# A change to a kernel

A Trainium2 kernel in Tile. Each change is traced through the code before it is run; then its result is given, and at the end why.

## The kernel

This version passes the check below. Parts that the changes do not touch are left out, as marked.

~~~python
from contextlib import ExitStack
import concourse.bass as bass
import concourse.tile as tile
from concourse import mybir
from concourse._compat import with_exitstack
from concourse.masks import make_identity
F32 = mybir.dt.float32
BF16 = mybir.dt.bfloat16
F16 = mybir.dt.float16
I32 = mybir.dt.int32
AF = mybir.ActivationFunctionType
OP = mybir.AluOpType
AX = mybir.AxisListType
P = 128
ALPHA = 0.2
EPS = 1e-5
TILES = 35
GT = 5
PITCH = 36
CHUNK = 15
RUN = 72
KC = 5
def bcast(ap, parts=P):
    return bass.AP(tensor=ap.tensor, offset=ap.offset, ap=[[0, parts], *[list(x) for x in ap.ap]])
@with_exitstack
def kernel_body(ctx: ExitStack, tc: tile.TileContext, x, src, dst, w_heads, b_heads, a_heads,
# ... lines 27 to 29 left out
    N, F = x.shape
    E = src.shape[0]
    H, D = b_heads.shape
    HD = H * D
    R1 = HD + H
    R2 = F + 1
    NE = w1.shape[0]
    KF = F // P
    KH = HD // P
    NB = -(-N // P)
    LAST = N - (NB - 1) * P
    EP = 125
    EC = E // EP
    assert EP * EC == E
    CAP = TILES * P
    PIT = PITCH * P
    SLOTS = NB * PIT + E + RUN
    W = CHUNK * KC
    SEGS = EC // W
    assert SEGS * W == EC and 2 * NB <= P and RUN <= (PITCH - TILES) * P
    CB = 7
    assert NB % CB == 0
    tiles = [TILES] * NB
    mean_tiles = (E - N) * LAST // N + LAST
    tiles[NB - 1] = min(TILES, -(-(mean_tiles + 256) // (P * GT)) * GT)
    RBL = 3
    NCH = -(-NB // RBL)
    ZROW = NB * P
    dram = ctx.enter_context(tc.tile_pool(name="dram", bufs=1, space=bass.MemoryType.DRAM))
    srt = dram.tile([2 * SLOTS, 1], F16, name="srt")
    srow = dram.tile([NB * PIT], BF16, name="srow")
    tab1 = dram.tile([NB * P + 1, R1], F32, name="tab1")
# ... lines 62 to 76 stand in the diff
    nc.gpsimd.iota(iota_e, pattern=[[1, NE]], base=0, channel_multiplier=0, allow_small_or_imprecise_dtypes=True)
    zero = const.tile([1, R1], F32, name="zero")
    nc.vector.memset(zero, 0.0)
    nc.sync.dma_start(tab1[ZROW:, :], zero)
    nc.sync.dma_start(tab2[ZROW:, :], zero[:, :R2])
    dst_idx = [const.tile([P, RBL * PITCH], I32, name=f"dst_idx{c}") for c in range(NCH)]
    sloc = [const.tile([P, RBL * PITCH], F32, name=f"sloc{c}") for c in range(NCH)]
    over_i = const.tile([1, 1], I32, name="over_i")
    s1 = const.tile([P, NB, H], F32, name="s1")
    s2 = const.tile([P, NB, 1], F32, name="s2")
    sel1 = const.tile([P, NB, 3, H], BF16, name="sel1")
    sel2 = const.tile([P, NB, 3, 1], BF16, name="sel2")
    def pieces(pool, to, of, k):
        left = pool.tile([P, NB, k], F32, name=f"left{k}")
        nc.vector.tensor_copy(to[:, :, 0, :], of)
        nc.vector.tensor_sub(left, of, to[:, :, 0, :])
        nc.vector.tensor_copy(to[:, :, 1, :], left)
# ... lines 94 to 99 stand in the diff
    nc.sync.dma_start(src_i, src.rearrange("(p c) -> p c", p=EP))
    dst_i = sp.tile([EP, EC], I32, name="dst_i")
    nc.scalar.dma_start(dst_i, dst.rearrange("(p c) -> p c", p=EP))
    none = sp.tile([P, NB * PITCH], F16, name="none")
    nc.gpsimd.memset(none, 0.0)
    for i in range(2):
        nc.sync.dma_start(srt[i * SLOTS:i * SLOTS + NB * PIT, :].rearrange("(p c) k -> p (c k)", p=P), none)
    block_no = sp.tile([EP, NB, W], F16, name="block_no")
    nc.gpsimd.iota(block_no, pattern=[[1, NB], [0, W]], base=0, channel_multiplier=0,
                   allow_small_or_imprecise_dtypes=True)
    place_no = sp.tile([EP, RUN, W], F16, name="place_no")
    nc.gpsimd.iota(place_no, pattern=[[1, RUN], [0, W]], base=0, channel_multiplier=0,
                   allow_small_or_imprecise_dtypes=True)
    before = sp.tile([P, P], F16, name="before")
    nc.vector.tensor_scalar(before, iota_n, iota_p, None, op0=OP.is_gt)
    eye = sp.tile([P, P], F16, name="eye")
    nc.vector.tensor_copy(eye, ident)
    ones = sp.tile([P, P], F32, name="ones")
    nc.vector.memset(ones, 1.0)
    tmp = sp.tile([EP, EC], I32, name="tmp")
    tmp2 = sp.tile([EP, EC], I32, name="tmp2")
    dig = sp.tile([EP, EC], F16, name="dig")
    nc.vector.tensor_single_scalar(tmp, src_i, 7, op=OP.logical_shift_right)
    nc.vector.tensor_copy(dig, tmp)
    kept = sp.tile([EP, 2, EC], F16, name="kept")
    nc.vector.tensor_scalar(tmp, src_i, P - 1, 3, op0=OP.bitwise_and, op1=OP.logical_shift_left)
    nc.vector.tensor_single_scalar(tmp2, dst_i, 10, op=OP.logical_shift_right)
    nc.vector.scalar_tensor_tensor(kept[:, 0, :], tmp, 8.0, tmp2, op0=OP.add, op1=OP.add)
# ... lines 128 to 133 left out
    for d in range(1, CHUNK):
        same = sw.tile([EP, SEGS, CHUNK - 1, KC], F16, name="same")
        nc.vector.tensor_tensor(same[:, :, d - 1:, :], digs[:, :, d:, :], digs[:, :, :CHUNK - d, :], op=OP.is_equal)
# ... lines 137 to 139 left out
    nc.vector.tensor_single_scalar(start, iota_p, float(NB), op=OP.is_ge)
    nc.vector.tensor_scalar_mul(start, start, float(SLOTS - NB * PIT))
    nc.vector.scalar_tensor_tensor(start, iota_p, float(PIT), start, op0=OP.mult, op1=OP.add)
# ... lines 143 to 145 left out
    def batches(n, of):
        return [(i, min(i + of, n)) for i in range(0, n, of)]
    for g in range(SEGS):
        cols = slice(g * W, (g + 1) * W)
        here = sw.tile([EP, NB, W], F16, name="here", bufs=1)
        for lo, hi in batches(NB, 25):
            nc.vector.tensor_tensor(here[:, lo:hi], dig[:, None, cols].to_broadcast([EP, hi - lo, W]),
                                    block_no[:, lo:hi], op=OP.is_equal)
        up_ps = bank("ps", "up_ps")
# ... lines 155 to 161 left out
        pos = bank("pt", "pos")
        for lo, hi in batches(NB, 10):
            mine = sw.tile([EP, 10, W], F16, name="mine", bufs=3)
            nc.vector.tensor_mul(
                mine[:, :hi - lo].rearrange("p b (j k) -> p b j k", j=CHUNK),
                here[:, lo:hi].rearrange("p b (j k) -> p b j k", j=CHUNK),
                up[:EP, lo:hi, None, :].to_broadcast([EP, hi - lo, CHUNK, KC]))
            for b in range(lo, hi):
                nc.tensor.matmul(pos[:EP, :W], eye[:EP, :EP], mine[:, b - lo, :], start=(b == 0), stop=(b == NB - 1))
        place = sw.tile([EP, W], F16, name="place")
        nc.vector.tensor_add(place, pos[:EP, :W], left[:, cols])
        slot = sw.tile([EP, RUN, W], F16, name="slot")
        for r0, r1 in batches(RUN, 36):
            nc.vector.tensor_tensor(slot[:, r0:r1], place[:, None, :].to_broadcast([EP, r1 - r0, W]),
                                    place_no[:, r0:r1], op=OP.is_equal)
        what = sw.tile([EP, B2, W], F16, name="what")
        for i in range(2):
            for lo, hi in batches(NB, 25):
                nc.vector.tensor_mul(what[:, i * NB + lo:i * NB + hi], here[:, lo:hi],
                                     kept[:, i, None, cols].to_broadcast([EP, hi - lo, W]))
        c0 = g * KC
        nc.vector.tensor_tensor_scan(end[:B2, 1 + c0:1 + c0 + KC], count[:B2, c0:c0 + KC], count[:B2, c0:c0 + KC],
                                     initial=end[:B2, c0:c0 + 1], op0=OP.add, op1=OP.max)
        to = sw.tile([P, KC], I32, name="to")
        nc.vector.tensor_copy(to[:B2], end[:B2, c0:c0 + KC])
        for k in range(KC):
            run_ps = bank("acc", "run_ps")
# ... lines 189 to 191 left out
            run = sw.tile([P, RUN], F16, name="run", bufs=4)
            nc.scalar.copy(run[:B2], run_ps[:B2, :RUN])
            nc.gpsimd.indirect_dma_start(
                out=srt, out_offset=bass.IndirectOffsetOnAxis(ap=to[:B2, k:k + 1], axis=0),
                in_=run[:B2], in_offset=None)
    most = sp.tile([P, 2], F32, name="most")
    nc.vector.tensor_reduce(most[:NB, :1], count[:NB], axis=AX.X, op=OP.max)
# ... lines 199 to 201 left out
    nc.vector.tensor_single_scalar(room, iota_p, float(NB - 1), op=OP.is_ge)
    nc.vector.tensor_scalar(room, room, float((tiles[NB - 1] - TILES) * P), float(CAP), op0=OP.mult, op1=OP.add)
    nc.vector.tensor_tensor(most[:NB, 1:], most[:NB, 1:], room[:NB], op=OP.is_gt)
    over_ps = bank("pt", "over_ps")
    nc.tensor.matmul(over_ps[:, :2], ones[:NB, :], most[:NB, :], start=True, stop=True)
    over = sp.tile([P, 1], F32, name="over")
    nc.vector.tensor_reduce(over, over_ps[:, :2], axis=AX.X, op=OP.max)
# ... lines 209 to 211 left out
    nc.vector.tensor_scalar(good, over, -1.0, 1.0, op0=OP.mult, op1=OP.add)
    with ExitStack() as hs:
        hp = hs.enter_context(tc.tile_pool(name="h_c", bufs=1))
        hw = hs.enter_context(tc.tile_pool(name="h_w", bufs=2))
        C1 = HD + 2 * H
        wt = hp.tile([P, KF, C1], F32, name="wt")
        nc.scalar.dma_start(wt[:, :, :HD], w_heads.rearrange("(k p) n -> p k n", p=P))
        bias = hp.tile([P, C1], F32, name="bias")
        nc.scalar.dma_start(bias[:, :HD], bcast(b_heads.rearrange("h d -> (h d)")))
        pr = hp.tile([P, H, D], F32, name="pr")
        for i, part in enumerate((a_heads[:, D:], a_heads[:, :D])):
            av = hp.tile([P, H, D], F32, name=f"a_{i}")
            nc.scalar.dma_start(av, bcast(part))
            to = slice(HD + i * H, HD + (i + 1) * H)
            for of in [wt[:, k, :] for k in range(KF)] + [bias]:
                nc.vector.tensor_mul(pr, of[:, :HD].rearrange("p (h d) -> p h d", h=H), av)
                nc.vector.tensor_reduce(of[:, to], pr, axis=AX.X, op=OP.add)
# ... lines 229 to 231 left out
        nc.vector.tensor_copy(rest, bias[:1, :])
# ... lines 233 to 239 left out
        for c0 in range(0, NB, CB):
            xc = hw.tile([P, CB, F], F32, name="xc")
            full = min(CB, N // P - c0)
            if full < CB:
                nc.gpsimd.memset(xc[:, full, :], 0.0)
                nc.sync.dma_start(xc[:LAST, full, :], x[(NB - 1) * P:, :])
            nc.sync.dma_start(xc[:, :full, :], x[c0 * P:(c0 + full) * P, :].rearrange("(b p) f -> p b f", p=P))
            st = hw.tile([P, CB, nc.vector.BN_STATS_DIM], F32, name="st")
            mv = hw.tile([P, CB, 2], F32, name="mv")
            for i in range(CB):
                nc.vector.bn_stats(st[:, i, :], xc[:, i, :])
# ... lines 251 to 256 left out
            nc.vector.scalar_tensor_tensor(shift, mv[:, :, 0], -1.0, rstd, op0=OP.mult, op1=OP.mult)
            for i in range(CB):
                b = c0 + i
                xn = hw.tile([P, F], F32, name="xn")
                nc.scalar.activation(xn, xc[:, i, :], AF.Identity, scale=rstd[:, i:i + 1], bias=shift[:, i:i + 1])
                pt = bank("pt", "pt")
                for k in range(KF):
                    nc.tensor.transpose(pt[:, k * P:(k + 1) * P], xn[:, k * P:(k + 1) * P], ident)
                xt = hw.tile([P, KF, P], F32, name="xt")
                nc.scalar.copy(xt.rearrange("p k n -> p (k n)"), pt[:, :F])
                ph = bank("acc", "ph")
                pk = bank("ps", "pk")
                nc.tensor.matmul(ph, ones3, b3[:, :HD], start=True, stop=False)
                for k in range(KF):
                    nc.tensor.matmul(ph, xt[:, k, :], wt[:, k, :HD], start=False, stop=(k == KF - 1))
                nc.tensor.matmul(pk[:, :2 * H], ones3, b3[:, HD:], start=True, stop=False)
                for k in range(KF):
                    nc.tensor.matmul(pk[:, :2 * H], xt[:, k, :], wt[:, k, HD:], start=False, stop=(k == KF - 1))
                row = hw.tile([P, R1], F32, name="row")
                nc.scalar.copy(row[:, :HD], ph)
                nc.scalar.copy(row[:, HD:], pk[:, :H])
                nc.scalar.copy(s1[:, b, :], pk[:, H:2 * H])
                nc.sync.dma_start(tab1[b * P:(b + 1) * P, :], row)
        nc.sync.dma_start(ssrc1.rearrange("(b p) h -> p b h", p=P), s1)
        pieces(hp, sel1, s1, H)
    for c in range(NCH):
        n = min(RBL, NB - c * RBL) * PITCH
        t0 = c * RBL * PIT
        got = sw.tile([P, 2, P], F16, name="got")
        for i in range(2):
            nc.sync.dma_start(got[:n, i, :], srt[i * SLOTS + t0:i * SLOTS + t0 + n * P, :].rearrange(
                "(t p) k -> t (p k)", p=P))
        num = sw.tile([P, P], I32, name="num")
        nc.vector.tensor_scalar_mul(num[:n], got[:n, 0, :], good[:n])
        own = sw.tile([P, P], I32, name="own")
        nc.vector.tensor_single_scalar(own[:n], num[:n], 3, op=OP.logical_shift_right)
        lf = sw.tile([P, P], F32, name="lf")
        nc.vector.tensor_scalar_add(lf[:n], own[:n], -1.0)
        lb = sw.tile([P, P], BF16, name="lb")
        nc.vector.tensor_copy(lb[:n], lf[:n])
        nc.sync.dma_start(srow[t0:t0 + n * P].rearrange("(t p) -> t p", p=P), lb[:n])
        nc.vector.tensor_single_scalar(num[:n], num[:n], 7, op=OP.bitwise_and)
        df = sw.tile([P, P], F32, name="df")
        nc.vector.scalar_tensor_tensor(df[:n], num[:n], 1024.0, got[:n, 1, :], op0=OP.mult, op1=OP.add)
        void = sw.tile([P, P], F32, name="void")
        nc.vector.tensor_single_scalar(void[:n], lf[:n], 0.0, op=OP.is_lt)
        nc.vector.scalar_tensor_tensor(df[:n], void[:n], float(2 * ZROW), df[:n], op0=OP.mult, op1=OP.add)
        nc.vector.tensor_scalar_min(df[:n], df[:n], float(ZROW))
        pe = bank("pt", "pe")
        nc.tensor.transpose(pe[:, :n], df[:n, :], ident[:n, :n])
        nc.tensor.transpose(pe[:, P:P + n], lf[:n, :], ident[:n, :n])
        nc.vector.tensor_copy(dst_idx[c][:, :n], pe[:, :n])
# ... lines 309 to 386 stand in the diff
        gd = es.enter_context(tc.tile_pool(name=f"any_d{layer}", bufs=1, space=bass.MemoryType.DRAM))
        gc = es.enter_context(tc.tile_pool(name=f"any_c{layer}", bufs=1))
        gw = es.enter_context(tc.tile_pool(name=f"any_w{layer}", bufs=1))
        sums = gd.tile([rows + P, width], F32, name=f"sums{layer}")
        zeros = gc.tile([P, width], F32, name="zeros")
        nc.vector.memset(zeros, 0.0)
        for b in range(NB + 1):
            nc.sync.dma_start(sums[b * P:(b + 1) * P, :], zeros)
        lower = gc.tile([P, P], F32, name="lower")
        nc.vector.tensor_scalar(lower, iota_n, iota_p, None, op0=OP.is_lt)
        with tc.For_i(0, EC, 1) as i:
            si = gw.tile([EP, 1], I32, name="si")
            nc.sync.dma_start(si, src.rearrange("(p c) -> p c", p=EP)[:, bass.ds(i, 1)])
            di = gw.tile([EP, 1], I32, name="di")
            nc.sync.dma_start(di, dst.rearrange("(p c) -> p c", p=EP)[:, bass.ds(i, 1)])
            gt = gw.tile([EP, row], F32, name="gt_any")
            nc.gpsimd.indirect_dma_start(out=gt, out_offset=None, in_=table,
                                         in_offset=bass.IndirectOffsetOnAxis(ap=di, axis=0))
            sg = gw.tile([EP, k], F32, name="sg")
            nc.gpsimd.indirect_dma_start(out=sg, out_offset=None, in_=ssrc,
                                         in_offset=bass.IndirectOffsetOnAxis(ap=si, axis=0))
            nc.vector.tensor_add(sg, sg, gt[:, width:])
            ee = gw.tile([EP, k], F32, name="ee_any")
            edge_weights(gw, ee, sg)
            hv = gt[:, :width].rearrange("p (h d) -> p h d", h=k)
            nc.vector.tensor_mul(hv, hv, ee[:, :, None].to_broadcast([EP, k, width // k]))
# ... lines 413 to 416 left out
            pt = bank("pt", "pt_any")
            nc.tensor.transpose(pt[:, :EP], wide, ident[:EP, :EP])
            same = gw.tile([EP, EP], F32, name="same")
            nc.vector.tensor_scalar(same, pt[:EP, :EP], sf, None, op0=OP.is_equal)
# ... lines 421 to 423 left out
            nc.vector.tensor_reduce(many, prev, axis=AX.X, op=OP.max)
            to = gw.tile([EP, 1], F32, name="to")
            nc.vector.tensor_scalar(to, iota_p[:EP], float(rows), sf, op0=OP.add, op1=OP.subtract)
            nc.vector.scalar_tensor_tensor(to, to, many, sf, op0=OP.mult, op1=OP.add)
            ti = gw.tile([EP, 1], I32, name="ti")
            nc.vector.tensor_copy(ti, to)
            acc = bank("acc", "acc_any")
            nc.tensor.matmul(acc[:EP, :width], same, gt[:, :width], start=True, stop=True)
            old = gw.tile([EP, width], F32, name="old")
            nc.gpsimd.indirect_dma_start(out=old, out_offset=None, in_=sums,
                                         in_offset=bass.IndirectOffsetOnAxis(ap=ti, axis=0))
            nc.vector.tensor_add(old, old, acc[:EP, :width])
            nc.gpsimd.indirect_dma_start(out=sums, out_offset=bass.IndirectOffsetOnAxis(ap=ti, axis=0),
                                         in_=old, in_offset=None)
        return sums
    def middle(ms):
        mc = ms.enter_context(tc.tile_pool(name="mid_c", bufs=1))
        mw = ms.enter_context(tc.tile_pool(name="mid_w", bufs=2))
        C2 = F + 2
        gam = mc.tile([P, KH], F32, name="gam")
        bet = mc.tile([P, KH], F32, name="bet")
        with nc.allow_non_contiguous_dma(reason="a column of 128 features"):
            nc.scalar.dma_start(gam, g_heads.rearrange("h d -> (h d)").rearrange("(k p) -> p k", p=P))
            nc.scalar.dma_start(bet, beta_heads.rearrange("h d -> (h d)").rearrange("(k p) -> p k", p=P))
        wo = mc.tile([P, KH, C2], F32, name="wo")
        nc.scalar.dma_start(wo[:, :, :F], w_out.rearrange("(k p) n -> p k n", p=P))
        bo = mc.tile([P, C2], F32, name="bo")
        nc.scalar.dma_start(bo[:, :F], bcast(b_out))
        ao = mc.tile([P, 2, F], F32, name="ao")
        nc.scalar.dma_start(ao, bcast(a_out.rearrange("(s f) -> s f", s=2)))
        pr = mc.tile([P, F], F32, name="pr_m")
        for i in range(2):
            for of in [wo[:, k, :] for k in range(KH)] + [bo]:
                nc.vector.scalar_tensor_tensor(pr, of[:, :F], 1.0, ao[:, 1 - i, :], op0=OP.mult, op1=OP.mult,
# ... lines 458 to 464 stand in the diff
        def block_done(b, acc):
            av = acc.rearrange("p (h d) -> p h d", h=H)
            mean = mw.tile([P, H], F32, name="mean")
            nc.vector.tensor_reduce(mean, av, axis=AX.X, op=OP.add)
            nc.vector.tensor_scalar_mul(mean, mean, 1.0 / D)
            hc = mw.tile([P, H, D], F32, name="hc")
# ... lines 471 to 486 stand in the diff
                nc.scalar.activation(ht[:, k, :], pt[:, k * P:(k + 1) * P], AF.Relu, scale=gam[:, k:k + 1],
# ... lines 488 to 497 stand in the diff
            nc.vector.tensor_copy(s2[:, b, :], row[:, R2:])
        return block_done
    def tail(ts):
        BB = 4
        tp = ts.enter_context(tc.tile_pool(name="tok_c", bufs=1))
        tw = ts.enter_context(tc.tile_pool(name="tok_w", bufs=2))
        gam2 = tp.tile([P, F], F32, name="gam2")
        nc.scalar.dma_start(gam2, bcast(g_out))
        bet2 = tp.tile([P, F], F32, name="bet2")
        nc.scalar.dma_start(bet2, bcast(beta_out))
        rws = tp.tile([P, KF, NE], F32, name="rws")
        nc.scalar.dma_start(rws, router.rearrange("(k p) e -> p k e", p=P))
        w1s = tp.tile([P, NE, KF, F], F32, name="w1s")
        nc.scalar.dma_start(w1s, w1.rearrange("e (k p) n -> p e k n", p=P))
        b1s = tp.tile([P, NE, KF], F32, name="b1s")
        nc.scalar.dma_start(b1s, b1)
        b2s = tp.tile([NE, F], F32, name="b2s")
        nc.scalar.dma_start(b2s, b2)
        w2s = tp.tile([P, NE, KF, F], F32, name="w2s")
        for e in range(NE):
            nc.scalar.dma_start(w2s[:, e], w2[e].rearrange("(k p) n -> p k n", p=P))
        def load_x(c0):
            xq = tw.tile([P, BB, F], F32, name="xq", bufs=3)
            nb = min(BB, NB - c0)
            full = min(nb, N // P - c0)
            if full < nb:
                nc.vector.memset(xq[:, full, :], 0.0)
                nc.sync.dma_start(xq[:LAST, full, :], x[(NB - 1) * P:, :])
# ... lines 526 to 532 stand in the diff
            nc.vector.bn_aggr(m2, s6)
# ... lines 534 to 542 stand in the diff
            c0 = b - i
            nb = min(BB, NB - c0)
            if i == 0:
# ... lines 546 to 579 stand in the diff
                return tw.tile([P, BB, *dims], F32, name=name)[:, :nb]
            iota_b = iota_e[:, None, :].to_broadcast([P, nb, NE])
            red = scratch("red")
            nc.vector.tensor_reduce(red, logits, axis=AX.X, op=OP.max)
# ... lines 584 to 589 stand in the diff
            tops = []
            for i in range(2):
                top = scratch(f"top{i}")
                nc.vector.tensor_reduce(top, prob, axis=AX.X, op=OP.max)
                eq = scratch(f"eq{i}", NE)
                nc.vector.tensor_tensor(eq, prob, over_experts(top), op=OP.is_equal)
                nc.vector.scalar_tensor_tensor(eq, eq, -float(NE), iota_b, op0=OP.mult, op1=OP.add)
                lowest = scratch(f"lowest{i}")
                nc.vector.tensor_reduce(lowest, eq, axis=AX.X, op=OP.min)
                nc.vector.tensor_scalar_add(lowest, lowest, float(NE))
                one = scratch(f"one{i}", NE)
                nc.vector.tensor_tensor(one, iota_b, over_experts(lowest), op=OP.is_equal)
# ... lines 602 to 607 stand in the diff
            nc.vector.reciprocal(red, red)
# ... lines 609 to 674 stand in the diff
                nc.sync.dma_start(ssrc2.rearrange("(b p) h -> p b h", p=P), s2)
            sums = every_edge(es, 2, tab2, ssrc2, 1, F)
            done, more = tail(es)
            bw = es.enter_context(tc.tile_pool(name="back2", bufs=2))
# ... lines 679 to 685 stand in the diff
    import concourse.bacc as bacc
    from concourse.bass_utils import run_bass_kernel_spmd
    a = {k: np.asarray(v) for k, v in inputs.items()}
    H, D, F = a["L0_gnn_W_heads"].shape
    NE = a["L0_ffn_b1"].shape[0]
    laid = {
        "x": a["x"],
        "src": a["src"],
        "dst": a["dst"],
        "w_heads": a["L0_gnn_W_heads"].transpose(2, 0, 1).reshape(F, H * D),
        "b_heads": a["L0_gnn_b_heads"],
        "a_heads": a["L0_gnn_a_heads"],
        "g_heads": a["L0_gnn_g_heads"],
        "beta_heads": a["L0_gnn_beta_heads"],
        "w_out": a["L0_gnn_W_out"].T,
        "b_out": a["L0_gnn_b_out"],
        "a_out": a["L0_gnn_a_out"],
        "g_out": a["L0_gnn_g_out"],
        "beta_out": a["L0_gnn_beta_out"],
        "router": a["L0_ffn_router_w"].T,
        "w1": a["L0_ffn_w1"],
        "b1": a["L0_ffn_b1"].reshape(NE, F // P, P).transpose(2, 0, 1),
        "w2": a["L0_ffn_w2"],
        "b2": a["L0_ffn_b2"],
    }
    nc = bacc.Bacc("TRN2", target_bir_lowering=False, num_devices=1)
    arrays, args = {}, []
    for name, v in laid.items():
        v = np.ascontiguousarray(v)
        arrays[f"in_{name}_dram"] = v
        args.append(nc.dram_tensor(f"in_{name}_dram", v.shape, mybir.dt.from_np(v.dtype), kind="ExternalInput").ap())
    args.append(nc.dram_tensor("out_dram", a["x"].shape, F32, kind="ExternalOutput").ap())
# ... lines 718 to 721 left out
~~~

## The check

Each version is built for the chip and then run in the instruction-level simulator with its race detector on. The run must end, and the outputs must be finite and agree with the reference within bounds. A version can fail by a data race, a semaphore race, a deadlock, NaN or inf, wrong values, a read of memory that it has not written, or a refusal by the build. The simulator fills memory that was never written with NaN and refuses most reads of bytes that still belong to an earlier tile. Tile gives a tile its slot at its first write; tiles of one tag take their slots in the order in which the code first writes them, while other ready work may be reordered; a deadlock over slots is found when the kernel is built.

## Change 1, to the kernel above

~~~diff
--- before.py
+++ after.py
@@ -62,15 +62,17 @@
     ssrc1 = dram.tile([NB * P, H], F32, name="ssrc1")
     tab2 = dram.tile([NB * P + 1, R2], F32, name="tab2")
     const = ctx.enter_context(tc.tile_pool(name="const", bufs=1))
-    psum = ctx.enter_context(tc.tile_pool(name="psum", bufs=2, space=bass.MemoryType.PSUM))
+    banks = {}
+    def psum_of(stage, es, **bufs):
+        assert sum(bufs.values()) <= 8
+        banks["pool"] = es.enter_context(tc.tile_pool(name=f"psum_{stage}", bufs=1, space=bass.MemoryType.PSUM))
+        banks["bufs"] = bufs
     def bank(tag, name):
-        return psum.tile([P, 512], F32, tag=tag, name=name, bufs=1 if tag in ("ph", "iota") else 2)
+        return banks["pool"].tile([P, 512], F32, tag=tag, name=name, bufs=banks["bufs"][tag])
     ident = const.tile([P, P], F32, name="ident")
     make_identity(nc, ident)
     iota_n = const.tile([P, P], F32, name="iota_n")
     nc.gpsimd.iota(iota_n, pattern=[[1, P]], base=0, channel_multiplier=0, allow_small_or_imprecise_dtypes=True)
-    iota_ps = psum.tile([P, 512], F32, tag="iota", name="iota_ps", bufs=1)
-    nc.vector.tensor_copy(iota_ps[:, :P], iota_n)
     iota_p = const.tile([P, 1], F32, name="iota_p")
     nc.gpsimd.iota(iota_p, pattern=[[0, 1]], base=0, channel_multiplier=1, allow_small_or_imprecise_dtypes=True)
     iota_e = const.tile([P, NE], F32, name="iota_e")
@@ -94,6 +96,7 @@
         nc.vector.tensor_sub(left, left, to[:, :, 1, :])
         nc.vector.tensor_copy(to[:, :, 2, :], left)
     sort = ExitStack()
+    psum_of("sort", sort, acc=2, ps=2, pt=2, ph=1)
     sp = sort.enter_context(tc.tile_pool(name="sort", bufs=1))
     sw = sort.enter_context(tc.tile_pool(name="sort_w", bufs=2))
     src_i = sp.tile([EP, EC], I32, name="src_i")
@@ -309,78 +312,98 @@
         nc.vector.tensor_copy(sloc[c][:, :n], pe[:, P:P + n])
     sort.close()
     def edge_weights(pool, ee, sc):
-        lr = pool.tile(list(sc.shape), F32, name="lr")
+        lr = pool.tile(list(sc.shape), F32, name="lr", bufs=2)
         nc.vector.scalar_tensor_tensor(lr, sc, ALPHA, sc, op0=OP.mult, op1=OP.max)
         nc.scalar.activation(ee, lr, AF.Exp, scale=-1.0)
     def edges(es, layer, table, sel, k, width, block_done, more=None):
         row = width + k
-        eb = es.enter_context(tc.tile_pool(name=f"edge_b{layer}", bufs=6))
-        ew = es.enter_context(tc.tile_pool(name=f"edge_w{layer}", bufs=2))
-        state = {}
-        def first(b, g):
-            rb = eb.tile([P, GT * P], BF16, name="rb")
+        GB = 6 if k > 1 else 8
+        RB = 6
+        eb = es.enter_context(tc.tile_pool(name=f"edge_b{layer}", bufs=1))
+        if k > 1:
+            iota_ps = bank("iota", "iota_ps")
+            nc.vector.tensor_copy(iota_ps[:, :P], iota_n)
+        groups = [(b, g) for b in range(NB) for g in range(tiles[b] // GT)]
+        now = [{} for _ in groups]
+        accs = {}
+        def tile_of(n, name, shape, bufs, dtype=F32):
+            now[n][name] = eb.tile(shape, dtype, name=name, bufs=bufs)
+            return now[n][name]
+        def where(n):
+            b, g = groups[n]
+            return b, b // RBL, (b % RBL) * PITCH + g * GT
+        def sources(n):
+            b, g = groups[n]
             r0 = b * PIT + g * GT * P
-            nc.sync.dma_start(rb, bcast(srow[r0:r0 + GT * P]))
-            c, t0 = b // RBL, (b % RBL) * PITCH + g * GT
-            gt = ew.tile([P, GT, row], F32, name="gt", bufs=4)
+            nc.sync.dma_start(tile_of(n, "rb", [P, GT * P], RB, BF16), bcast(srow[r0:r0 + GT * P]))
+        def gather(n):
+            b, c, t0 = where(n)
+            gt = tile_of(n, "gt", [P, GT, row], GB)
             for j in range(GT):
                 nc.gpsimd.indirect_dma_start(
                     out=gt[:, j, :], out_offset=None, in_=table,
                     in_offset=bass.IndirectOffsetOnAxis(ap=dst_idx[c][:, t0 + j:t0 + j + 1], axis=0))
-            ot = ew.tile([P, GT * P], BF16, name="ot")
-            nc.vector.tensor_scalar(ot, rb, iota_p, None, op0=OP.is_equal)
-            ps = bank("ps", "ps")
+        def one_hot(n):
+            nc.vector.tensor_scalar(tile_of(n, "ot", [P, GT * P], 3, BF16), now[n]["rb"], iota_p, None, op0=OP.is_equal)
+        def source_sums(n):
+            ot = now[n]["ot"]
+            ps = now[n]["ps"] = bank("ps", "ps")
             for j in range(GT):
                 nc.tensor.matmul(ps[:, j * 3 * k:(j + 1) * 3 * k], ot[:, j * P:(j + 1) * P],
-                                 sel[:, b].rearrange("p t k -> p (t k)"), start=True, stop=True)
-            ssum = ps[:, 128:128 + GT * k].rearrange("p (j k) -> p j k", j=GT)
-            nc.vector.tensor_reduce(ssum, ps[:, :GT * 3 * k].rearrange("p (j t k) -> p j k t", j=GT, t=3), axis=AX.X,
-                                    op=OP.add)
-            sc = ew.tile([P, GT, k], F32, name="sc")
-            nc.vector.tensor_add(sc, ssum, gt[:, :, width:])
+                                 sel[:, groups[n][0]].rearrange("p t k -> p (t k)"), start=True, stop=True)
+        def weigh(n):
+            ssum = eb.tile([P, GT, k], F32, name="ssum", bufs=2)
+            nc.vector.tensor_reduce(ssum, now[n]["ps"][:, :GT * 3 * k].rearrange("p (j t k) -> p j k t", j=GT, t=3),
+                                    axis=AX.X, op=OP.add)
+            nc.vector.tensor_add(ssum, ssum, now[n]["gt"][:, :, width:])
             if k > 1:
-                ee = ps[:, 256:256 + GT * k].rearrange("p (j k) -> p j k", j=GT)
+                ee = now[n]["ee"] = bank("ee", "ee")[:, :GT * k].rearrange("p (j k) -> p j k", j=GT)
             else:
-                ee = ew.tile([P, GT, k], F32, name="ee")
-            edge_weights(ew, ee, sc)
-            hot = ew.tile([P, GT, P], F32, name="hot")
+                ee = tile_of(n, "ee", [P, GT, k], 3)
+            edge_weights(eb, ee, ssum)
+        def messages(n):
+            b, c, t0 = where(n)
+            gt, ee = now[n]["gt"], now[n]["ee"]
+            hot = tile_of(n, "hot", [P, GT, P], 3)
             sl = sloc[c][:, t0:t0 + GT]
             if k > 1:
                 nc.vector.tensor_tensor(hot, iota_ps[:, None, :P].to_broadcast([P, GT, P]),
                                         sl[:, :, None].to_broadcast([P, GT, P]), op=OP.is_equal)
-            else:
-                for j in range(GT):
-                    nc.vector.tensor_scalar(hot[:, j, :], iota_n, sl[:, j:j + 1], ee[:, j, :],
-                                            op0=OP.is_equal, op1=OP.mult)
-            return gt, ee, hot
-        def second(b, g, got):
-            gt, ee, hot = got
-            if g == 0:
-                state["acc"] = bank("acc", "acc")
-            acc = state["acc"]
-            if k > 1:
-                msg = ew.tile([P, GT, width], F32, name="msg")
+                msg = tile_of(n, "msg", [P, GT, width], 3)
                 nc.vector.tensor_mul(msg.rearrange("p j (h d) -> p j h d", h=k),
                                      gt[:, :, :width].rearrange("p j (h d) -> p j h d", h=k),
                                      ee[:, :, :, None].to_broadcast([P, GT, k, width // k]))
             else:
-                msg = gt
+                now[n]["msg"] = gt
+                for j in range(GT):
+                    nc.vector.tensor_scalar(hot[:, j, :], iota_n, sl[:, j:j + 1], ee[:, j, :],
+                                            op0=OP.is_equal, op1=OP.mult)
+        def add(n):
+            b, g = groups[n]
             last = tiles[b] // GT - 1
+            if g == 0:
+                accs[b] = bank("acc", "acc")
             for j in range(GT):
-                nc.tensor.matmul(acc[:, :width], hot[:, j, :], msg[:, j, :width], start=(g == 0 and j == 0),
-                                 stop=(g == last and j == GT - 1))
-            if g == last:
-                block_done(b, acc[:, :width])
-        pending = None
-        for b in range(NB):
-            for g in range(tiles[b] // GT):
-                got = first(b, g)
-                if pending is not None:
-                    second(*pending)
-                    if more:
-                        more()
-                pending = (b, g, got)
-        second(*pending)
+                nc.tensor.matmul(accs[b][:, :width], now[n]["hot"][:, j, :], now[n]["msg"][:, j, :width],
+                                 start=(g == 0 and j == 0), stop=(g == last and j == GT - 1))
+            now[n] = None
+            return b if g == last else None
+        stages = [(weigh, 2), (messages, 1), (source_sums, 4), (add, 0), (one_hot, 5), (sources, 5 + RB), (gather, GB)]
+        running = []
+        t = -5 - RB
+        with tc.manual_schedule():
+            while t < len(groups) or running or (more and more(len(groups))):
+                for stage, ahead in stages:
+                    if 0 <= t + ahead < len(groups):
+                        b = stage(t + ahead)
+                        if b is not None:
+                            running.append((t + 2, block_done(b, accs.pop(b)[:, :width])))
+                for of in list(running):
+                    if of[0] <= t and next(of[1], True):
+                        running.remove(of)
+                if more and t < len(groups):
+                    more()
+                t += 1
     def every_edge(es, layer, table, ssrc, k, width):
         row = width + k
         rows = NB * P
@@ -458,7 +481,7 @@
                                                accum_out=of[:, F + i:F + i + 1])
         ones_m = mc.tile([P, P], F32, name="ones_m")
         nc.vector.memset(ones_m, 1.0)
-        pw = bank("pt", "pw")
+        pw = bank("acc", "pw")
         for k in range(KH):
             nc.tensor.matmul(pw[:, :C2], ones_m, wo[:, k, :], start=(k == 0), stop=(k == KH - 1))
         nc.vector.tensor_sub(bo, bo, pw[:, :C2])
@@ -471,16 +494,20 @@
             nc.vector.tensor_sub(hc, av, mean[:, :, None].to_broadcast([P, H, D]))
             sq = mw.tile([P, H, D], F32, name="sq")
             nc.scalar.activation(sq, hc, AF.Square)
+            yield
             rs = mw.tile([P, H], F32, name="rs")
             nc.vector.tensor_reduce(rs, sq, axis=AX.X, op=OP.add)
             nc.vector.tensor_scalar(rs, rs, 1.0 / D, EPS, op0=OP.mult, op1=OP.add)
             nc.scalar.activation(rs, rs, AF.Sqrt)
+            yield
             nc.vector.reciprocal(rs, rs)
             nc.vector.tensor_mul(hc, hc, rs[:, :, None].to_broadcast([P, H, D]))
             hf = hc.rearrange("p h d -> p (h d)")
-            pt = bank("pt", "pt2")
+            pt = bank("mid", "pt2")
             for k in range(KH):
                 nc.tensor.transpose(pt[:, k * P:(k + 1) * P], hf[:, k * P:(k + 1) * P], ident)
+            yield
+            yield
             ht = mw.tile([P, KH, P], F32, name="ht")
             ex = mw.tile([P, KH, P], F32, name="ex")
             for k in range(KH):
@@ -488,10 +515,13 @@
                                      bias=bet[:, k:k + 1])
                 nc.scalar.activation(ex[:, k, :], pt[:, k * P:(k + 1) * P], AF.Exp, scale=gam[:, k:k + 1],
                                      bias=bet[:, k:k + 1])
+            yield
             nc.vector.scalar_tensor_tensor(ht, ex, 1.0, ht, op0=OP.min, op1=OP.add)
-            ph = bank("ph", "ph2")
+            ph = bank("mid", "ph2")
             for k in range(KH):
                 nc.tensor.matmul(ph[:, :C2], ht[:, k, :], wo[:, k, :], start=(k == 0), stop=(k == KH - 1))
+            yield
+            yield
             row = mw.tile([P, C2], F32, name="row2")
             nc.vector.tensor_add(row, ph[:, :C2], bo)
             nc.sync.dma_start(tab2[b * P:(b + 1) * P, :], row[:, :R2])
@@ -526,7 +556,7 @@
             if full:
                 nc.sync.dma_start(xq[:, :full, :], x[c0 * P:(c0 + full) * P, :].rearrange("(b p) f -> p b f", p=P))
             return xq
-        def normed(to, of):
+        def scale_of(of):
             s6 = tw.tile([P, nc.vector.BN_STATS_DIM], F32, name="s6")
             m2 = tw.tile([P, 2], F32, name="m2")
             nc.vector.bn_stats(s6, of)
@@ -534,9 +564,11 @@
             r = tw.tile([P, 1], F32, name="r")
             nc.vector.tensor_scalar_add(r, m2[:, 1:], EPS)
             nc.scalar.activation(r, r, AF.Sqrt)
+            return m2, r
+        def normed(to, of, m2, r):
             nc.vector.reciprocal(r, r)
             nc.vector.tensor_scalar(to, of, m2[:, 0:1], r, op0=OP.subtract, op1=OP.mult)
-        state = {"next": load_x(0)}
+        state = {"next": load_x(0), "credit": 0.0}
         todo = []
         def block_done(b, acc):
             i = b % BB
@@ -546,34 +578,48 @@
                 state["x"] = state["next"]
                 if c0 + BB < NB:
                     state["next"] = load_x(c0 + BB)
+                while len(todo) > 1:
+                    more(1)
                 state["tokt"] = tw.tile([P, KF, BB * P], F32, name="tokt")
                 state["logits"] = tw.tile([P, BB, NE], F32, name="logits")
             xq, tokt, logits = state["x"], state["tokt"], state["logits"]
+            xc = xq[:, i, :]
+            m2, r = scale_of(acc)
+            yield
             hb = tw.tile([P, F], F32, name="hb")
-            normed(hb, acc)
+            normed(hb, acc, m2, r)
             nc.vector.tensor_mul(hb, hb, gam2)
             nc.vector.tensor_add(hb, hb, bet2)
             ex = tw.tile([P, F], F32, name="ex2")
             nc.scalar.activation(ex, hb, AF.Exp)
+            yield
             nc.vector.tensor_scalar(ex, ex, 1.0, -1.0, op0=OP.min, op1=OP.add)
             nc.vector.scalar_tensor_tensor(ex, hb, 0.0, ex, op0=OP.max, op1=OP.add)
-            xc = xq[:, i, :]
             nc.vector.tensor_add(xc, xc, ex)
+            m2, r = scale_of(xc)
+            yield
             tok = tw.tile([P, F], F32, name="tok")
-            normed(tok, xc)
+            normed(tok, xc, m2, r)
             nc.vector.tensor_add(xc, xc, tok)
             pt = bank("pt", "pt3")
             for k in range(KF):
                 nc.tensor.transpose(pt[:, k * P:(k + 1) * P], tok[:, k * P:(k + 1) * P], ident)
+            yield
+            yield
             nc.scalar.copy(tokt[:, :, i * P:(i + 1) * P], pt[:, :F].rearrange("p (k n) -> p k n", k=KF))
+            yield
             pl = bank("pt", "pl")
             for k in range(KF):
                 nc.tensor.matmul(pl[:, :NE], tokt[:, k, i * P:(i + 1) * P], rws[:, k, :],
                                  start=(k == 0), stop=(k == KF - 1))
+            yield
+            yield
             nc.vector.tensor_copy(logits[:, i, :], pl[:, :NE])
             if i == nb - 1:
-                todo.append(experts(c0, nb, xq, tokt, routes(logits[:, :nb, :], nb)))
-        def routes(logits, nb):
+                comb = tw.tile([P, BB, NE], F32, name="comb")
+                yield from routes(logits[:, :nb, :], nb, comb[:, :nb])
+                todo.append(experts(c0, nb, xq, tokt, comb))
+        def routes(logits, nb, comb):
             def over_experts(v):
                 return v[:, :, None].to_broadcast([P, nb, NE])
             def scratch(name, *dims):
@@ -584,6 +630,7 @@
             nc.vector.tensor_sub(logits, logits, over_experts(red))
             prob = scratch("prob", NE)
             nc.scalar.activation(prob, logits, AF.Exp)
+            yield
             nc.vector.tensor_reduce(red, prob, axis=AX.X, op=OP.add)
             nc.vector.reciprocal(red, red)
             nc.vector.tensor_mul(prob, prob, over_experts(red))
@@ -602,6 +649,7 @@
                 if i == 0:
                     nc.vector.scalar_tensor_tensor(prob, one, -2.0, prob, op0=OP.mult, op1=OP.add)
                 tops.append((top, one))
+                yield
             (t0, o0), (t1, o1) = tops
             nc.vector.tensor_add(red, t0, t1)
             nc.vector.tensor_scalar_max(red, red, 1e-12)
@@ -609,66 +657,101 @@
             for t, o in tops:
                 nc.vector.tensor_mul(t, t, red)
                 nc.vector.tensor_mul(o, o, over_experts(t))
-            comb = tw.tile([P, BB, NE], F32, name="comb")
-            nc.vector.tensor_add(comb[:, :nb], o0, o1)
-            return comb
+            nc.vector.tensor_add(comb, o0, o1)
         def experts(c0, nb, xq, tokt, comb):
             W = nb * P
-            for i in range(nb):
-                pc = bank("ph", "pc")
-                nc.tensor.transpose(pc[:NE, :P], comb[:, i, :], ident)
-                ct = tw.tile([NE, P], F32, name="ct")
-                nc.vector.tensor_copy(ct, pc[:NE, :P])
-                pb2 = bank("iota", "pb2")
-                nc.tensor.matmul(pb2[:, :F], ct, b2s, start=True, stop=True)
-                nc.vector.tensor_add(xq[:, i, :], xq[:, i, :], pb2[:, :F])
-            yield True
-            for e in range(NE):
-                h1 = tw.tile([P, KF, BB * P], F32, name="h1")
-                for f in range(KF):
-                    ph = bank("pt", "ph3")
+            pairs = [(i, min(i + 2, nb)) for i in range(0, nb, 2)]
+            ct = tw.tile([NE, BB * P], F32, name="ct")
+            def combine():
+                pc = bank("ffn", "pc")
+                for i in range(nb):
+                    nc.tensor.transpose(pc[:NE, i * P:(i + 1) * P], comb[:, i, :], ident)
+                return lambda: nc.vector.tensor_copy(ct[:, :W], pc[:NE, :W])
+            def biases(lo, hi):
+                pb2 = bank("ffn", "pb2")
+                for i in range(lo, hi):
+                    nc.tensor.matmul(pb2[:, (i - lo) * F:(i - lo + 1) * F], ct[:, i * P:(i + 1) * P], b2s,
+                                     start=True, stop=True)
+                return lambda: nc.vector.tensor_add(
+                    xq[:, lo:hi, :], xq[:, lo:hi, :], pb2[:, :(hi - lo) * F].rearrange("p (i f) -> p i f", f=F))
+            def inner(e, f, h1):
+                ph = bank("ffn", "ph3")
+                for k in range(KF):
+                    nc.tensor.matmul(ph[:, :W], w1s[:, e, k, f * P:(f + 1) * P], tokt[:, k, :W],
+                                     start=(k == 0), stop=(k == KF - 1))
+                return lambda: nc.scalar.activation(h1[:, f, :W], ph[:, :W], AF.Gelu, bias=b1s[:, e, f:f + 1])
+            def outer(e, lo, hi, h1):
+                py = bank("ffn", "py")
+                for i in range(lo, hi):
                     for k in range(KF):
-                        nc.tensor.matmul(ph[:, :W], w1s[:, e, k, f * P:(f + 1) * P], tokt[:, k, :W],
-                                         start=(k == 0), stop=(k == KF - 1))
-                    nc.scalar.activation(h1[:, f, :W], ph[:, :W], AF.Gelu, bias=b1s[:, e, f:f + 1])
+                        nc.tensor.matmul(py[:, (i - lo) * F:(i - lo + 1) * F], h1[:, k, i * P:(i + 1) * P],
+                                         w2s[:, e, k, :], start=(k == 0), stop=(k == KF - 1))
+                def take():
+                    for i in range(lo, hi):
+                        nc.vector.scalar_tensor_tensor(xq[:, i, :], py[:, (i - lo) * F:(i - lo + 1) * F],
+                                                       comb[:, i, e:e + 1], xq[:, i, :], op0=OP.mult, op1=OP.add)
+                return take
+            def all_steps():
+                yield combine()
+                h1s = {}
+                for e in range(NE + 1):
+                    if e < NE:
+                        h1s[e] = tw.tile([P, KF, BB * P], F32, name="h1")
+                        for f in range(KF):
+                            yield inner(e, f, h1s[e])
+                    for lo, hi in pairs:
+                        if e == 0:
+                            yield biases(lo, hi)
+                        else:
+                            yield outer(e - 1, lo, hi, h1s[e - 1])
+            behind = []
+            for take in all_steps():
+                if len(behind) > 1:
+                    behind.pop(0)()
+                behind.append(take)
                 yield True
-                for i in range(nb):
-                    py = bank(("ph", "iota")[i % 2], "py")
-                    for k in range(KF):
-                        nc.tensor.matmul(py[:, :F], h1[:, k, i * P:(i + 1) * P], w2s[:, e, k, :],
-                                         start=(k == 0), stop=(k == KF - 1))
-                    nc.vector.scalar_tensor_tensor(xq[:, i, :], py[:, :F], comb[:, i, e:e + 1], xq[:, i, :],
-                                                   op0=OP.mult, op1=OP.add)
+            for take in behind:
+                take()
                 yield True
             if c0 + nb == NB:
                 nc.sync.dma_start(out[(NB - 1) * P:, :], xq[:LAST, nb - 1, :])
                 nb -= 1
             if nb:
                 nc.sync.dma_start(out[c0 * P:(c0 + nb) * P, :].rearrange("(b p) f -> p b f", p=P), xq[:, :nb, :])
-        def more(steps=1):
+        def more(steps=None):
+            if steps is None:
+                state["credit"] = min(state["credit"] + 1.5, 2.0)
+                steps = int(state["credit"])
+                state["credit"] -= steps
+            some = bool(todo)
             while todo and steps:
                 if next(todo[0], None):
                     steps -= 1
                 else:
                     todo.pop(0)
+            return some
         return block_done, more
     with ExitStack() as es:
+        psum_of("first", es, acc=2, ps=2, ee=2, mid=1, iota=1)
         edges(es, 1, tab1, sel1, H, HD, middle(es))
         pieces(es.enter_context(tc.tile_pool(name="sel2", bufs=1)), sel2, s2, 1)
     with ExitStack() as es:
+        psum_of("second", es, acc=2, ps=2, ffn=3, pt=1)
         done, more = tail(es)
         edges(es, 2, tab2, sel2, 1, F, done, more)
-        more(NE * 64)
     with tc.If(nc.values_load(over_i[:1, :1], min_val=0, max_val=1) > 0):
         with ExitStack() as es:
+            psum_of("first_any", es, acc=2, pt=2, mid=1)
             sums = every_edge(es, 1, tab1, ssrc1, H, HD)
             done = middle(es)
             bw = es.enter_context(tc.tile_pool(name="back", bufs=2))
             for b in range(NB):
                 got = bw.tile([P, HD], F32, name="got")
                 nc.sync.dma_start(got, sums[b * P:(b + 1) * P, :])
-                done(b, got)
+                for _ in done(b, got):
+                    pass
         with ExitStack() as es:
+            psum_of("second_any", es, acc=1, pt=2, ffn=3)
             gd = es.enter_context(tc.tile_pool(name="any_s", bufs=1, space=bass.MemoryType.DRAM))
             ssrc2 = gd.tile([NB * P, 1], F32, name="ssrc2")
             with nc.allow_non_contiguous_dma(reason="one element of a node"):
@@ -679,7 +762,8 @@
             for b in range(NB):
                 got = bw.tile([P, F], F32, name="got2")
                 nc.sync.dma_start(got, sums[b * P:(b + 1) * P, :])
-                done(b, got)
+                for _ in done(b, got):
+                    pass
                 more(NE * 64)
 def kernel(**inputs):
     import numpy as np
~~~

### Trace

1. Hunks in order.
- Pool `psum` becomes stage pools through `psum_of`; `iota_ps` moves into `edges`.
- The sort stage gets 2+2+2+1 banks.
- `edges` is rewritten as stages with tags `rb`, `gt`, `ot`, `ps`, `ssum`, `ee`, `hot`, `msg`, `acc`, issued under `tc.manual_schedule()`.
- `pw` moves to tag `acc`; `pt2` and `ph2` share tag `mid`.
- `block_done` in `middle` and in `tail` become generators; `normed` is split.
- `routes` writes a `comb` passed in.
- `experts` becomes small steps on tag `ffn`, with results taken two steps late; `more` gains a credit of 1.5 per group.
- The drivers drain the generators, and the fallback gets its own pools.

2. Bank totals. sort is 7, first is 2+2+2+1+1=8, second is 2+2+3+1=8, first_any is 5, second_any is 6. The PSUM page gives 8 banks of 2 KiB, and each `[P, 512]` F32 tile is one bank. Printed tags all exist in their stage: `acc`/`mid` for `middle`, `pt`/`ffn` for `tail`, `acc`/`pt` for `every_edge`. `iota_ps` is written by `nc.vector.tensor_copy(iota_ps[:, :P], iota_n)` when k>1, before its reads. Parts of the sort are left out.

3. Does the stage order respect the slots? The start is t=-11. At t=-11 `sources(0)` runs, at t=-5 `one_hot(0)` then `sources(6)`. With 6 `rb` slots, group 6 reuses group 0 just after its last reader. At t, `weigh(t+2)` comes before `source_sums(t+4)`, so two `ps` banks suffice. `one_hot(t+5)` replaces `ot` of t+2, read at t-2. `hot` and `msg` of t+1 replace t-2, whose `add` ran at t-2. `add(t)` comes before `gather(t+GB)`, so `gt` is free too, also where `msg` is `gt`. Sound in the middle; at the end the range test simply skips stages.

4. Sizes. The assertions and fits (`NB % CB == 0`, 125 rows, W=75, CAP 4480, ids split at 1024 with three high bits) suit N=6250, E=206250: NB=49, LAST=106. Then `mean_tiles` = 3392+106 = 3498, and the last block has ceil(3754/640)*5 = 30 tiles, or 6 groups; the others have 7. This is inferred, since the input shapes are not printed.

5. Does `mid` with one slot hold? In `middle`, let the first trip be T. `pt2` is written at T+2 and read at T+4; `ph2` is written at T+5 and read at T+7. The next block starts at T+7, or at T+6 for the last one, so its `pt2` comes at T+8 at the earliest. The single slot has been read by then. `acc` is read in the first trip, two ticks after its last `add`, while its slot returns two blocks later.

6. Operand rules. `ee` in PSUM is written by ScalarE as F32 and multiplied with `gt` from SBUF. `hot` uses one PSUM and one SBUF input. `take` in `outer` reads `py` in PSUM and `xq`, `comb` in SBUF. Each DVE operation has at most one PSUM tensor input, as the PSUM page demands. Two column ranges of one `py` bank are opened one after another, each complete before the next start, so clearing the bits loses nothing.

7. The `ffn` slots. `all_steps` emits a new bank while `behind` holds two, then pops one: three live at most, and bufs=3. `ct` is written by combine's take, popped after `inner(0,1)`, before `biases`. `h1` of e is complete before `outer(e)` one round later. No shortage there.

8. Layer 2 block trips. Step 0 is `scale_of(acc)`; step 3 writes `pt3`, step 5 copies it; step 6 writes `pl`, step 8 reads it and enters `routes`; steps 9 and 10 are the two tops; step 11 ends and runs `todo.append`. The next block's `pt3` is at 7+3=10, later than 8, so pt=1 holds.

9. Does `xq` with bufs=3 hold? Let S_q be the tick at which quad q begins. Quads 0 and 1 use loads 0 and 1. At S_1 load 2 is issued, at S_2 load 3, which needs the slot of load 0. All accesses of quad 0's `xq`, its output DMA included, must then be already issued. Block 3 starts at S_1-7, so `experts(0)` joins `todo` at S_1-7+11 = S_1+4. `running` is stepped before `more()`, so `more()` serves it at S_1+4 through S_1+27, 24 calls. Credit alternates 1 and 2: 36 steps.

10. How many steps does one quad need? `pairs` with `2*F` columns in a bank fits F=256, KF=2. With NE=8: 1 combine, 8 times (2 inner + 2 pair steps), 2 final outers = 35. Each gives `yield True`, and the `behind` loop gives two more: 37. The output DMA follows on a 38th `next`. NE is not printed; NE=4 would give 21 and close the question, while a rate of 1.5 over 28 ticks (42) looks chosen for 37.

11. At S_2 the order is `state["next"] = load_x(c0 + BB)` first and `while len(todo) > 1: more(1)` after it. `todo` has one entry (quad 1 joins at S_2+4), so the loop does nothing anyway. With 36 of 37 steps done, quad 0 still owes its last `take` on `xq[:, 2:4]` and its `nc.sync.dma_start(out[...], xq...)`. The load is a sync DMA whose slot waits for that output DMA, which is later on the same sync queue. Under the manual order nothing moves it ahead. That is a cycle over a slot.

12. Do other quad tiles suffer? `tokt` of quad 2 is first written at S_2+5 and `comb` at S_3+4, both after the remaining two steps. Only `xq` is short. In the old code the experts had 17 steps for 28 ticks, so `load_x` was safe there.

13. Remaining: the tail loop `more(len(groups))` empties `todo`; the last quad has nb=1 and `ct[:, :W]` matches. The fallback drains each block with `for _ in done(b, got)` and then calls `more(NE * 64)`. Nothing else stands out.

14. Weighing: the edge pipeline and PSUM slots close. The `xq` reload at the third quad does not close if NE=8 and F=256, and would be met when the kernel is built. The doubt is the unseen NE and F. The forecast is a deadlock over the `xq` slot.

Verdict before the run: it deadlocks (chance of passing: 40 in 100).

### Result

The version deadlocked.

~~~text
DeadlockException: Deadlock detected!
Tile xq_26233 (needed by I-26234, InstDMACopy from kernel.py::557) is waiting for a slot of tag 'xq' (without tag= or offset=, a tile's tag is its name) of pool 'tok_w' (bufs=3); all of that tag's slots are held by xq_22622, xq_23231, xq_24614.
Tile gt_26685 (needed by I-26688, InstDMACopy from kernel.py::343) is waiting for a slot of tag 'gt' (without tag= or offset=, a tile's tag is its name) of pool 'edge_b2' (bufs=8); all of that tag's slots are held by gt_26217, gt_26275, gt_26333, gt_26401, gt_26462, gt_26524, gt_26574, gt_26629.
If the tiles on a line above must be live at the same time, raise bufs= for their tag or give some of them another tag.
  line 802, in kernel: with tile.TileContext(nc) as tc:
~~~

## Trying a fix

Step 11 found it: `xq_26233` is load 3, held out by loads 0 to 2, `bufs=3`; `gt_26685` stalls behind it. All of `todo` must finish before `load_x`. Separately, with one pair, the last `outer` precedes its second Gelu `take`; that take must come first.

~~~diff
--- before.py
+++ after.py
@@ -577,8 +577,8 @@
             if i == 0:
                 state["x"] = state["next"]
+                while todo:
+                    more(1)
                 if c0 + BB < NB:
                     state["next"] = load_x(c0 + BB)
-                while len(todo) > 1:
-                    more(1)
                 state["tokt"] = tw.tile([P, KF, BB * P], F32, name="tokt")
                 state["logits"] = tw.tile([P, BB, NE], F32, name="logits")
@@ -696,4 +696,6 @@
                 h1s = {}
                 for e in range(NE + 1):
+                    if e == NE:
+                        behind.pop(0)()
                     if e < NE:
                         h1s[e] = tw.tile([P, KF, BB * P], F32, name="h1")
~~~

At each quad start, `todo` holds only the experts of two quads back; finishing them issues their output DMA before the load reusing that `xq` slot. No tile or bank is added. The extra pop writes the second half of `h1` before the last `outer` reads it when `nb` is 1, and shortens `behind`, so three `ffn` banks suffice. The remaining risk is another fault that the deadlock hid, in simulation or in left-out lines. Chance of passing: 82 in 100.

The patched version passed the check.

The run confirms both hunks together, untried on a chip; neither was tested alone. They cure the fault: the output DMA is issued before the load, and the Gelu result before its reader. They issue the leftover expert steps at the start of a quad's first block. By the count below, a fourth `xq` slot alone would let the load through, but not the `comb` of block 48. For two pairs the extra pop is unneeded.

## Why change 1 failed

The printed slot rule decides the case: a tile takes its slot at its first write, and tiles of one tag are first written in code order. The two waits in the message fit `tc.manual_schedule()` keeping the written order on each queue, which is inferred, since its code is not printed: the store, written after the load on the same queue, does not pass it. Before the change, each quad's 17 steps, one per group, fitted within 28 groups.

For `h1` the rule is that a reader counts on the writes issued before it. With two pairs, enough `outer` steps lie between the second Gelu and its reader; with one pair the two-step delay leaves too few.

On a chip. The build stops while the instructions are being ordered, so no program exists and nothing reaches a chip.

The trace in hindsight. Steps 9 to 11 decided it and hold when recounted with eight experts and `KF` = 2, as do the bank totals. N, NE and F were unprinted; the `xq` message fits eight experts and contradicts the four-expert alternative of 21 steps. Step 8's "7+3=10" is 6+3=9 for the six-group last block, still later than 8.

Step 7's "`h1` of e is complete before `outer(e)` one round later" is false for a last quad with `nb` = 1: the last `outer` is issued before the second Gelu is taken. Step 13's "Nothing else stands out" missed that.

Step 12's "Only `xq` is short" holds at block 8 but not at the end. With 49 blocks, quad 10 joins `todo` at tick 320 and has 33 of its 37 steps done after tick 341. Block 48 would write a third live `comb` at tick 354, with two slots, while `more()` waits for `running` to empty. The patched version finishes quad 10 when block 48 begins, at tick 343, so its drain mends this as well, though no try named it. No run showed the `h1` or `comb` fault by itself.

To carry over. When work on a prefetched tile is spread over later ticks in a fixed issue order, count the tiles live at each new load (deferred, unfinished, current, next) and compare that count with the tag's `bufs`; a tile is live while any step on it, the final store included, is still to be issued. Recount at the last, shorter group: with fewer steps in a round, a result taken a fixed number of steps late may come after its reader.
